# A change to a kernel

A Trainium2 kernel in raw Bass. Each change is traced through the code before it is run; then its result is given, and at the end why.

## The inputs

The reference program's inputs, by name, type and shape:

~~~text
L0_attn_x: float32 [4, 2048, 512]
L0_attn_wq: float32 [512, 512]
L0_attn_wk: float32 [512, 512]
L0_attn_wv: float32 [512, 512]
L0_attn_wo: float32 [512, 512]
L0_ffn_Wq: float32 [512, 512]
L0_ffn_bq: float32 [512]
L0_ffn_Wk: float32 [512, 512]
L0_ffn_bk: float32 [512]
L0_ffn_Wv: float32 [512, 512]
L0_ffn_bv: float32 [512]
L0_ffn_Wp: float32 [512, 512]
L0_ffn_bp: float32 [512]
L0_ffn_Wr: float32 [15, 512]
L0_ffn_br: float32 [15]
L0_ffn_Ws: float32 [2, 512]
L0_ffn_bs: float32 [2]
L0_ffn_temperature: float32 [16, 1, 1]
L0_ffn_query_embedding: float32 [16, 1, 32]
~~~

## The kernel

This version passes the check below. Parts that the changes do not touch are left out, as marked.

~~~python
from contextlib import ExitStack
import concourse.bass as bass
from concourse import mybir
F32 = mybir.dt.float32
F32R = mybir.dt.float32r
I32 = mybir.dt.int32
ALU = mybir.AluOpType
ACT = mybir.ActivationFunctionType
AX = mybir.AxisListType
P = 128
B, S, D, H, HD = 4, 2048, 512, 16, 32
HG = P // HD
NG = H // HG
KC = D // P
TT = S // P
CH = 2
NCH = TT // CH
CT = CH * P
LC = 4
NLC = TT // LC
QN = 512
NQ = S // QN
FT = 4
NF = TT // FT
W6 = 6 * P
NR, NS = 15, 2
NGATE = NR + NS + 1
TOP = 3
DVE_SUMS = TT - 1 + TT // 2
POOL_SUMS = TT // 2
DEN_PARTS = 4
VW = HD + 1
LN_EPS, ATT_EPS = 1e-5, 1e-6
SHIFT = 65.0
BOUND2 = (2 * SHIFT) ** 2
def f32(ap):
    return ap.bitcast(F32)
def build(nc, x_d, w6_d, wop_d, wg_d, bqkv_d, bp_d, bg_d, temp_d, qe_d, out_d):
    o1_d = nc.dram_tensor("o1_scratch", [B, S, D], F32, kind="Internal").ap()
    hT_d = nc.dram_tensor("hT_scratch", [B, D, S], F32, kind="Internal").ap()
    with ExitStack() as ctx:
        def sem(name):
            return ctx.enter_context(nc.semaphore(name))
        counted = []
        def counter(name, ahead=0):
            counted.append((sem(name), 1 + ahead))
            return counted[-1][0]
        KB = 1024
        cursor = [17 * KB]
        def at(name, shape, dt, off):
            return nc.alloc_sbuf_tensor_at(name, shape, dt, offset=off)
        def sb(name, shape, dt):
            n = 4
            for d in shape[1:]:
                n *= d
            off = cursor[0]
            cursor[0] += (n + 31) // 32 * 32
            return at(name, shape, dt, off)
        xT = sb("xT", [P, KC, S], F32)
        kaug = sb("kaug", [P, HG, S], F32R)
        qaug = sb("qaug", [P, HG, S], F32R)
        w_hi = sb("w_hi", [P, KC, W6], F32R)
        w_lo = sb("w_lo", [P, KC, W6], F32R)
# ... lines 64 to 104 left out
        NZ = NR + NS + TOP
# ... lines 106 to 115 left out
        r1 = cursor[0]
# ... lines 117 to 120 left out
        qk = at("qk", [P, 2, CH, P], F32, r1 + 24 * KB)
        sq = at("sq", [P, CH, P], F32, r1 + 26 * KB)
        ksq = at("ksq", [P, CH, P], F32, r1 + 27 * KB)
        qh = at("qh", [P, CH, P], F32, r1 + 28 * KB)
        ex = at("ex", [P, LC, 2 * P], F32, r1)
        phi = at("phi", [P, LC, 2 * P], F32, r1 + 4 * KB)
        qkT = at("qkT", [P, LC, 2, P], F32, r1 + 8 * KB)
        v1 = at("v1", [P, LC, HG, VW], F32, r1 + 12 * KB)
        o1 = at("o1", [P, LC, P], F32, r1 + 12 * KB + 2112)
        kvm = at("kvm", [P, LC, HG, VW], F32, r1)
        c2 = r1 + 12 * KB + 2112 + 2048
        qbd = at("qbd", [P, LC, HG, P], F32, c2)
        am = at("am", [P, LC, HG, P], F32, c2 + 8 * KB)
        hT_out = [at(f"hT_out{s}", [P, QN], F32, c2 + (16 + 2 * s) * KB) for s in range(2)]
        r1_end = c2 + 20 * KB
        w_raw = at("w_raw", [P, KC, W6], F32, r1)
        wop_raw = at("wop_raw", [P, 2, KC, D], F32, r1 + 12 * KB)
        acc_pool = at("acc_pool", [P, 2, QN], F32, r1 + 28 * KB)
        hT_in = at("hT_in", [P, KC, FT * P], F32, r1)
        x_in = [at(f"x_in{s}", [P, LC, D], F32, r1 + (12 + s * 8) * KB) for s in range(2)]
        o1_in = at("o1_in", [P, FT, D], F32, r1 + 28 * KB)
        scan_q = at("scan_q", [P, P], F32R, r1)
        scan_m = at("scan_m", [P, P], F32, r1 + KB)
        r2 = (r1_end + 31) // 32 * 32
        lin = at("lin", [P, TT, 3 * P], F32, r2)
        prob = [[at(f"prob{t}{p}", [P, 2, QN], F32, r2 + (t * 2 + p) * 4 * KB) for p in range(2)] for t in range(2)]
        acc = [at(f"acc{p}", [P, 2, QN], F32, r2 + 16 * KB + p * 4 * KB) for p in range(2)]
        hT_hi1 = at("hT_hi1", [P, KC, FT * P], F32R, r2)
        hT_lo1 = at("hT_lo1", [P, KC, FT * P], F32R, r2 + 8 * KB)
        y = [at("y0", [P, FT, D], F32, r2 + 16 * KB), v[:].rearrange("p t (a n) -> p t a n", a=1).rearrange(
            "p (j r) a n -> p j (r a n)", j=FT)]
        assert r2 + 24 * KB <= nc.sbuf_usable_end, (r2 + 24 * KB, nc.sbuf_usable_end)
        wop_hi = kaug[:, 0:2, :].rearrange("p a (k n) -> p a k n", k=KC)
        wop_lo = kaug[:, 2:4, :].rearrange("p a (k n) -> p a k n", k=KC)
        hT_hi = [qaug[:, 0, :].rearrange("p (k n) -> p k n", k=KC), hT_hi1[:]]
        hT_lo = [qaug[:, 1, :].rearrange("p (k n) -> p k n", k=KC), hT_lo1[:]]
        oT_hi = qaug[:, 2, :].rearrange("p (k n) -> p k n", k=KC)
        oT_lo = qaug[:, 3, :].rearrange("p (k n) -> p k n", k=KC)
        low = ctx.enter_context(nc.psum_tensor("low", [P, 4, 512], F32))
        high = ctx.enter_context(nc.psum_tensor("high", [P, 4, 512], F32))
        flat = [t[:, i, :] for t in (low, high) for i in range(4)]
        places = [low[:, 0:2, :], low[:, 2:4, :], high[:, 0:2, :]]
# ... lines 163 to 173 left out
        w_loaded, w_split, w_hi_done = counter("w_loaded"), counter("w_split"), counter("w_hi_done")
# ... lines 175 to 191 left out
        summed, pool_summed = counter("summed"), counter("pool_summed")
        out_kept, den_done, rden_done, h_done = counter("out_kept"), counter("den_done"), counter("rden_done"), counter("h_done")
        hT_stored = [counter(f"hT_stored{s}") for s in range(2)]
        wop_loaded, wop_hi_done, wop_done = counter("wop_loaded"), counter("wop_hi_done"), counter("wop_done")
        hT_loaded, o1_loaded, xr_loaded = counter("hT_loaded"), counter("o1_loaded"), counter("xr_loaded")
        hT_hi_done, hT_done = counter("hT_hi_done"), counter("hT_done")
# ... lines 198 to 200 left out
        f_dve, yz_done, y_done = counter("f_dve"), counter("yz_done", FT), counter("y_done")
        y_biased = counter("y_biased")
        y_stored = [counter(f"y_stored{s}") for s in range(2)]
        NCONST = 5
        POOL_CONST = 8
        DVE_CONST = 16
        L_STEPS, SET_STEPS, G_STEPS, BOUND_STEPS, C_STEPS, F_STEPS = 2, 5, 6, 3, 10, 13
        dve_order = [(kt, p) for kt in range(1, TT) for p in range(2) if p == 0 or kt % 2]
        DVE_AT = {kp: i + 1 for i, kp in enumerate(dve_order)} | {(0, 0): 1}
        assert len(dve_order) == DVE_SUMS
        UNITS = 2 * TT
        def place(u, s):
            return (u + s * (UNITS % 3)) % 3
        def unit_before(n, u, s):
            if u >= 3:
                return n * UNITS + (u - 3) + 1
            return n * UNITS - UNITS + max(w for w in range(UNITS) if place(w, 1 - s) == place(u, s)) + 1
        def settle(eng):
            eng.sem_inc(settled, 1)
        block = ctx.enter_context(nc.Block())
        @block.sync
        def _(sp):
            sp.dma_start(w_raw[:], w6_d[0]).then_inc(w_loaded, 16)
            sp.dma_start(bias_g[:], bqkv_d[0].partition_broadcast(P)).then_inc(w_loaded, 16)
            for dst, src in (
# ... lines 226 to 234 left out
            def load_x(lb, batch, t, s):
                sp.wait_ge(xT_turned, (lb * NF + t - 1) * LC + LC + 1)
                sp.dma_start(x_in[s][:], x_d[batch, bass.ds(t * (LC * P), LC * P), :].rearrange(
                    "o (t p) d -> p (o t) d", p=P)).then_inc(x_loaded[s], 16)
# ... lines 239 to 241 left out
            with sp.Fori(0, B) as b:
                with sp.Fori(0, NG) as g:
# ... lines 244 to 252 left out
                    sp.wait_ge(scored, ig * (NQ * UNITS) + 1 + 1)
                    sp.dma_start(w_raw[:], w6_d[bass.ds((g + 1) % NG, 1)].rearrange("o p k n -> p (o k) n")).then_inc(
                        w_loaded, 16)
                    sp.dma_start(bias_g[:], bqkv_d[bass.ds((g + 1) % NG, 1), :].rearrange(
                        "o n -> (o n)").partition_broadcast(P)).then_inc(w_loaded, 16)
                    def store_h(i, s):
                        sp.wait_ge(h_done, ig * NQ + i * 2 + (s + 1) + 1)
                        sp.dma_start(hT_d[bass.ds(b, 1), bass.ds(g * P, P), bass.ds(i * (2 * QN) + s * QN, QN)].rearrange(
                            "o p n -> (o p) n"), hT_out[s][:]).then_inc(hT_stored[s], 16)
                    with sp.Fori(0, NQ // 2 - 1) as i:
                        store_h(i, 0)
                        store_h(i, 1)
                    store_h(NQ // 2 - 1, 0)
                sp.dma_start(wop_raw[:], wop_d).then_inc(wop_loaded, 16)
                def load(f, s, half):
                    n = b * NF + f
                    sp.wait_ge(hT_done, n + 1)
                    settle(sp)
                    sp.dma_start(hT_in[:], hT_d[bass.ds(b, 1), :, bass.ds(f * (FT * P), FT * P)].rearrange(
                        "o (k p) n -> p (o k) n", p=P)).then_inc(hT_loaded, 16)
                    sp.wait_ge(o1_turned, n * FT + 1)
                    sp.wait_ge(hT_stored[1], (b + 1) * (16 * NG * NQ // 2) + 1)
                    sp.dma_start(o1_in[:], o1_d[bass.ds(b, 1), bass.ds(f * (FT * P), FT * P), :].rearrange(
                        "o (t p) d -> p (o t) d", p=P)).then_inc(o1_loaded, 16)
                    sp.wait_ge(wop_done, (b + 1) * 2 + 1)
                    load_x(b + 1, bass.ds((b + 1) % B, 1), f, s)
                    sp.wait_ge(y_stored[s], (b * (NF // 2) + half) * 16 + 1)
                    sp.dma_start(y[s][:], x_d[bass.ds(b, 1), bass.ds(f * (FT * P), FT * P), :].rearrange(
                        "o (t p) d -> p (o t) d", p=P)).then_inc(xr_loaded, 16)
                def store(f, s):
                    sp.wait_ge(y_done, (b * NF + f) * FT + FT + 1)
                    sp.dma_start(out_d[bass.ds(b, 1), bass.ds(f * (FT * P), FT * P), :].rearrange(
                        "o (t p) d -> p (o t) d", p=P), y[s][:]).then_inc(y_stored[s], 16)
                sp.wait_ge(w_split, (b + 1) * NG + 1 + 1)
# ... lines 287 to 304 left out
        def _(pool):
# ... lines 306 to 309 left out
            g.memset(minus_half[:], -0.5).then_inc(pool_const, 1)
            pool.wait_ge(pool_const, 4)
            g.affine_select(out=ident[:], in_=ident[:], compare_op=ALU.not_equal, fill=1.0, base=0,
                            pattern=[[-1, P]], channel_multiplier=1).then_inc(pool_const, 1)
            g.affine_select(out=causal[:], in_=causal[:], compare_op=ALU.is_ge, fill=0.0, base=0,
                            pattern=[[1, P]], channel_multiplier=-1).then_inc(pool_const, 1)
            g.affine_select(out=headmask[:], in_=headmask[:], compare_op=ALU.is_ge, fill=0.0, base=0,
                            pattern=[[-HD, HG]], channel_multiplier=1).then_inc(pool_const, 1)
            pool.wait_ge(pool_const, 7)
            g.affine_select(out=headmask[:], in_=headmask[:], compare_op=ALU.is_ge, fill=0.0, base=HD - 1,
                            pattern=[[HD, HG]], channel_multiplier=-1).then_inc(pool_const, 1)
            def split_weights(n, k):
                if k == 0:
                    pool.wait_ge(w_loaded, n * 32 + 32 + 1)
                    settle(pool)
                g.tensor_copy(w_hi[:, k], w_raw[:, k]).then_inc(w_hi_done, 1)
                pool.wait_ge(w_hi_done, n * KC + (k + 1) + 1)
                ins = g.tensor_tensor(w_lo[:, k], w_raw[:, k], f32(w_hi[:, k]), ALU.subtract)
                if k == KC - 1:
                    ins.then_inc(w_split, 1)
            def rstd_of(lb, t):
                pool.wait_ge(ln_stats, lb * NF + t + 1 + 1)
                g.tensor_tensor(rstd[:], rstd[:], minus_half[:].rearrange("p a b -> p (a b)")[:, 0:LC],
                                ALU.pow).then_inc(ln_rstd, 1)
            for k in range(KC):
                split_weights(0, k)
            with pool.Fori(0, NF) as t:
                rstd_of(0, t)
            with pool.Fori(0, B) as b:
                with pool.Fori(0, NG) as gr:
                    ig = b * NG + gr
                    with pool.Fori(0, NCH) as c:
                        n = ig * NCH + c
                        pool.wait_ge(ss_ready, n + 1 + 1)
                        g.tensor_tensor(rn[:], ss[:], minus_half[:], ALU.pow).then_inc(rn_ready, 1)
                    def divide(q, s):
                        pool.wait_ge(rden_done, (ig * NQ + q) * DEN_PARTS + DEN_PARTS + 1)
                        g.tensor_tensor(hT_out[s][:], hT_out[s][:], rden[:], ALU.mult).then_inc(h_done, 1)
                    def sums(q, s, first, pieces):
                        n = ig * NQ + q
                        pool.wait_ge(den_done, n + 1)
                        for m in range(POOL_SUMS):
                            pool.wait_ge(exped, n * UNITS + (4 * m + 2) + 1)
                            if m == 0:
                                settle(pool)
                                g.tensor_copy(acc_pool[:], prob[0][1][:]).then_inc(pool_summed, 1)
                            else:
                                pool.wait_ge(pool_summed, n * POOL_SUMS + m + 1)
                                g.tensor_tensor(acc_pool[:], acc_pool[:], prob[0][1][:], ALU.add).then_inc(pool_summed, 1)
                            if m == 4 and not first:
                                divide(q - 1, 1 - s)
                            if m in (3, 6) and pieces:
                                split_weights(ig + 1, pieces.pop(0))
                    sums(0, 0, True, [0, 1])
                    with pool.Fori(0, NQ // 2 - 1) as i:
                        sums(i * 2 + 1, 1, False, [])
                        sums(i * 2 + 2, 0, False, [])
                    sums(NQ - 1, 1, False, [2, 3])
                    divide(NQ - 1, 1)
                pool.wait_ge(h_done, (b + 1) * (NG * NQ) + 1)
                settle(pool)
                with pool.Fori(0, NF // 2) as i:
                    for s in range(2):
                        f = i * 2 + s
                        n = b * NF + f
                        pool.wait_ge(hT_loaded, n * 16 + 16 + 1)
                        pool.wait_ge(yz_done, (n - 1) * FT + FT + 1)
                        settle(pool)
                        g.tensor_copy(hT_hi[s], hT_in[:]).then_inc(hT_hi_done, 1)
                        pool.wait_ge(hT_hi_done, n + 1 + 1)
                        g.tensor_tensor(hT_lo[s], hT_in[:], f32(hT_hi[s]), ALU.subtract).then_inc(hT_done, 1)
                        pool.wait_ge(xr_loaded, n * 16 + 16 + 1)
                        g.tensor_tensor(y[s][:], y[s][:], bp[:].unsqueeze(1).broadcast_to([P, FT, D]), ALU.add
                                        ).then_inc(y_biased, 1)
                        rstd_of(b + 1, f)
        @block.scalar
        def _(act):
# ... lines 387 to 392 left out
            def keep_x(lb, t, j):
                n = (lb * NF + t) * LC + j
                act.wait_ge(xT_turned, n + 1 + LC + 1)
                settle(act)
                s_.activation(xT[:, :, bass.ds(t * (LC * P) + j * P, P)], flat[3].rearrange("p (k n) -> p k n", k=KC),
                              ACT.Copy).then_inc(xT_kept, 1)
# ... lines 399 to 401 left out
            with act.Fori(0, B) as b:
                with act.Fori(0, NG) as g:
                    ig = b * NG + g
                    def part_x(c, s):
                        s_.activation(xs_hi[s][:], xT[:, :, bass.ds(c * CT, CT)], ACT.Copy).then_inc(xs_hi_done, 1)
                    def keep_q(c):
                        n = ig * NCH + c
                        for j in range(CH):
                            act.wait_ge(q_turned, n * CH + (j + 1) + 1)
                            settle(act)
                            s_.activation(qaug[:, :, bass.ds(c * CT + j * P, P)],
                                          flat[4 + j].rearrange("p (h n) -> p h n", h=HG),
                                          ACT.Copy).then_inc(q_kept, 1)
                    def chunk(c, s, first, last):
                        n = ig * NCH + c
                        if not last:
# ... lines 418 to 474 left out
                    act.wait_ge(o1_ready, (ig + 1) * (2 * NLC) + 1)
                    def exps(q, s, first=False):
                        n = ig * NQ + q
                        for kt in range(TT):
                            for p in range(2):
                                act.wait_ge(scored, n * UNITS + (2 * kt + p + 1) + 1)
                                back, n0 = (kt - 2, n) if kt >= 2 else (kt - 2 + TT, n - 1)
                                if kt >= 2 or not first:
                                    if p == 0:
                                        act.wait_ge(weighted, n0 * TT + (back + 1) + 1)
                                    if p == 1 and kt % 2 == 0:
                                        act.wait_ge(pool_summed, n0 * POOL_SUMS + (back // 2 + 1) + 1)
                                    else:
                                        act.wait_ge(summed, n0 * DVE_SUMS + DVE_AT[back, p] + 1)
                                s_.activation(prob[kt % 2][p][:], places[place(2 * kt + p, s)], ACT.Exp,
                                              bias=neg_shift[:, 0:1]).then_inc(exped, 1)
# ... lines 491 to 496 left out
                    act.dma_start(hT_d[bass.ds(b, 1), bass.ds(g * P, P), S - QN:S].rearrange("o p n -> (o p) n"),
                                  hT_out[(NQ - 1) % 2][:]).then_inc(hT_stored[(NQ - 1) % 2], 16)
                act.wait_ge(wop_loaded, b * 16 + 16 + 1)
                for a in range(2):
                    s_.activation(wop_hi[:, a], wop_raw[:, a], ACT.Copy).then_inc(wop_hi_done, 1)
                with act.Fori(0, NF) as f:
                    n = b * NF + f
                    def keep_o(j):
                        act.wait_ge(o1_turned, n * FT + (j + 1) + 1)
                        act.wait_ge(yz_done, (n - 1) * FT + (j + 1) + FT + 1)
                        s_.activation(oT_hi[:, :, j * P:(j + 1) * P], flat[j % 2].rearrange("p (k n) -> p k n", k=KC),
                                      ACT.Copy).then_inc(oT_hi_done, 1)
# ... lines 509 to 521 left out
        def _(pe):
            t_ = nc.tensor
            pe.wait_ge(pool_const, POOL_CONST)
            pe.wait_ge(dve_const, DVE_CONST + 1)
            def parts(out, hi, lo, whi, wlo, open_group=True):
                for k in range(KC):
                    t_.matmul(out, hi(k), whi(k), start=(k == 0 and open_group), stop=False)
                    t_.matmul(out, hi(k), wlo(k), start=False, stop=False)
                    last = t_.matmul(out, lo(k), whi(k), start=False, stop=(k == KC - 1))
                return last
            def turn_x(lb, t, s, j):
                n = (lb * NF + t) * LC + j
                if j == 0:
                    pe.wait_ge(ln_done, lb * NF + t + 1 + 1)
                pe.wait_ge(xT_kept, n + 1)
                for k in range(KC):
                    last = t_.transpose(flat[3][:, k * P:(k + 1) * P], x_in[s][:, j, k * P:(k + 1) * P], ident[:])
                last.then_inc(xT_turned, 1)
# ... lines 540 to 543 left out
            with pe.Fori(0, B) as b:
                with pe.Fori(0, NG) as g:
# ... lines 546 to 555 left out
                    def project(c, s):
                        n = ig * NCH + c
                        pe.wait_ge(xs_done, n + 1 + 1)
                        for j in range(CH):
# ... lines 560 to 569 left out
                            last.then_inc(proj_done, 1)
                    def turn(c, first):
                        n = ig * NCH + c
                        for what, cat, done, kept, turned, b0 in (
                            ("k", k_cat, k_cat_done, k_kept, k_turned, 6), ("q", q_cat, q_cat_done, q_kept, q_turned, 4)):
                            pe.wait_ge(done, n + 1 + 1)
                            if first and what == "k":
                                pe.wait_ge(bias_ready, ig + 1 + 1)
                            pe.wait_ge(kept, n * CH + 1)
                            for j in range(CH):
                                for h in range(HG):
                                    last = t_.transpose(flat[b0 + j][:, h * P:(h + 1) * P], f32(cat[:, j, h, :]), ident[:])
                                last.then_inc(turned, 1)
# ... lines 583 to 599 left out
                    with pe.Fori(0, NLC) as c:
# ... lines 601 to 611 left out
                        for t in range(LC):
                            t_.matmul(flat[6 + t // 3][:, (t % 3) * HG * VW:(t % 3 + 1) * HG * VW], phi[:, t, P:2 * P],
                                      v1[:, t].rearrange("p h e -> p (h e)"), start=True, stop=True).then_inc(kv_done, 1)
                        for t in range(LC):
                            pe.wait_ge(qbd_ready, m * LC + (t + 1) + 1)
                            pe.wait_ge(am_ready, m * LC + 1)
                            t_.matmul(flat[2 + t], qkT[:, t, 1, :], qbd[:, t].rearrange("p h n -> p (h n)"),
                                      start=True, stop=True).then_inc(at_done, 1)
                        pe.wait_ge(state_ready, m + 1 + 1)
                        for t in range(LC):
# ... lines 622 to 648 left out
                    settle(pe)
                    def score(q, s, u, first=False):
                        kt, p = u // 2, u % 2
                        if u >= 3 or not first:
                            pe.wait_ge(exped, unit_before(ig * NQ + q, u, s) + 1)
                        for a in range(2):
                            h = 2 * p + a
                            last = t_.matmul(places[place(u, s)][:, a, :], kaug[:, h, kt * P:(kt + 1) * P],
                                             qaug[:, h, bass.ds(q * QN, QN)], start=True, stop=True)
                        last.then_inc(scored, 1)
                    def weigh(q, kt):
                        pe.wait_ge(exped, (ig * NQ + q) * UNITS + (2 * kt + 2) + 1)
                        for h in range(HG):
                            last = t_.matmul(out_bank[h * HD:(h + 1) * HD, :], v[:, kt, h * HD:(h + 1) * HD],
                                             prob[kt % 2][h // 2][:, h % 2, :], start=(kt == 0), stop=(kt == TT - 1))
                        last.then_inc(weighted, 1)
                    def total(q):
                        n = ig * NQ + q
                        pe.wait_ge(summed, (n + 1) * DVE_SUMS + 1)
                        pe.wait_ge(pool_summed, (n + 1) * POOL_SUMS + 1)
                        pe.wait_ge(rden_done, n * DEN_PARTS + 1)
                        for i in range(2):
                            for h in range(i * 2, HG):
                                last = t_.matmul(den_bank[h * HD:(h + 1) * HD, :], ones32[:],
                                                 (acc_pool if i else acc[h // 2])[:, h % 2, :],
                                                 start=(i == 0), stop=(i == 1 or h < 2))
                        last.then_inc(den_done, 1)
                    def attend(q, s, first=False, last=False):
                        for kt in range(TT):
                            for u in (2 * kt + 2, 2 * kt + 3):
                                if u < UNITS:
                                    score(q, s, u, first)
                                elif not last:
                                    score(q + 1, 1 - s, u - UNITS)
                            if kt == 0 and not first:
                                total(q - 1)
                                pe.wait_ge(out_kept, ig * NQ + q + 1)
                            weigh(q, kt)
                    for u in range(2):
                        score(0, 0, u, first=True)
                    attend(0, 0, first=True)
                    with pe.Fori(0, NQ // 2 - 1) as i:
                        attend(i * 2 + 1, 1)
                        attend(i * 2 + 2, 0)
                    attend(NQ - 1, 1, last=True)
                    total(NQ - 1)
                pe.wait_ge(h_done, (b + 1) * (NG * NQ) + 1)
                settle(pe)
                with pe.Fori(0, NF // 2) as i:
                    for s in range(2):
                        f = i * 2 + s
                        n = b * NF + f
                        def turn_o(j):
                            if j == 0:
                                pe.wait_ge(o1_loaded, n * 16 + 16 + 1)
                            pe.wait_ge(oT_done, n * FT + max(j - 1, 0) + 1)
                            for k in range(KC):
                                last = t_.transpose(flat[j % 2][:, k * P:(k + 1) * P], o1_in[:, j, k * P:(k + 1) * P], ident[:])
                            last.then_inc(o1_turned, 1)
                        def out_o(j):
                            r = slice(j * P, (j + 1) * P)
                            pe.wait_ge(oT_done, n * FT + (j + 1) + 1)
                            pe.wait_ge(y_done, n * FT + max(j - 1, 0) + 1)
                            parts(flat[4 + j % 2], lambda k: oT_hi[:, k, r], lambda k: oT_lo[:, k, r],
                                  lambda k: wop_hi[:, 0, k, :], lambda k: wop_lo[:, 0, k, :])
                        def out_h(j):
                            r = slice(j * P, (j + 1) * P)
                            parts(flat[6 + j % 2], lambda k: hT_hi[s][:, k, r], lambda k: hT_lo[s][:, k, r],
                                  lambda k: wop_hi[:, 1, k, :], lambda k: wop_lo[:, 1, k, :]).then_inc(yz_done, 1)
# ... lines 718 to 721 left out
                        parts(flat[2][0:NGATE, :], lambda k: wg_hi[:, k, :], lambda k: wg_lo[:, k, :],
                              lambda k: hT_hi[s][:, k, :], lambda k: hT_lo[s][:, k, :]).then_inc(gateT_done, 1)
                        pe.wait_ge(wop_done, (b + 1) * 2 + 1)
                        out_o(0)
                        out_h(0)
# ... lines 727 to 745 left out
        def _(dve):
            v_ = nc.vector
            def linker(sem_, base):
                count = [0]
                def link(ins):
                    count[0] += 1
                    ins.then_inc(sem_, 1)
                    dve.wait_ge(sem_, base + count[0] + 1)
                    return count[0]
                return link
# ... lines 756 to 777 left out
            def normalise(lb, t, s, half):
# ... lines 779 to 789 left out
                assert link(ins) == L_STEPS
                v_.tensor_scalar(rstd[:], mv[:, :, 1], LN_EPS, None, ALU.add).then_inc(ln_stats, 1)
                dve.wait_ge(ln_rstd, n + 1 + 1)
                for j in range(LC):
                    ins = v_.tensor_scalar(xt[:, j, :], xt[:, j, :], mv[:, j, 0:1], rstd[:, j:j + 1],
                                           ALU.subtract, ALU.mult)
                ins.then_inc(ln_done, 1)
            def sum_x(lb, t):
                dve.wait_ge(xT_kept, (lb * NF + t) * LC + LC + 1)
                settle(dve)
                v_.tensor_reduce(xpart[:, :, bass.ds(t, 1)].rearrange("p k o -> p (k o)"),
                                 xT[:, :, bass.ds(t * (LC * P), LC * P)], AX.X, ALU.add).then_inc(xpart_done, 1)
            with dve.Fori(0, NF // 2) as i:
                for s in range(2):
                    normalise(0, i * 2 + s, s, i)
                    sum_x(0, i * 2 + s)
            with dve.Fori(0, B) as b:
# ... lines 807 to 812 left out
                with dve.Fori(0, NG) as g:
# ... lines 814 to 824 left out
                    dve.wait_ge(kmean_done, ig + 1 + 1)
                    v_.tensor_tensor(kmean_b[:], flat[6][:, 0:P], bias_g[:, P:2 * P], ALU.add).then_inc(bias_ready, 1)
                    dve.wait_ge(bias_ready, ig + 1 + 1)
                    assert link(v_.tensor_tensor(bias_g[:, P:2 * P], bias_g[:, P:2 * P], kmean_b[:], ALU.subtract)
                                ) == SET_STEPS
                    def part_x(c, s):
                        dve.wait_ge(xs_hi_done, ig * NCH + c + 1 + 1)
                        v_.tensor_tensor(xs_lo[s][:], xT[:, :, bass.ds(c * CT, CT)], f32(xs_hi[s][:]),
                                         ALU.subtract).then_inc(xs_done, 1)
                    def keep_k(c):
                        n = ig * NCH + c
                        for j in range(CH):
                            dve.wait_ge(k_turned, n * CH + (j + 1) + 1)
                            settle(dve)
                            v_.tensor_copy(kaug[:, :, bass.ds(c * CT + j * P, P)],
                                           flat[6 + j].rearrange("p (h n) -> p h n", h=HG)).then_inc(k_kept, 1)
                    def chunk(c, s, first, last):
                        n = ig * NCH + c
                        link = linker(g_dve, n * G_STEPS)
# ... lines 844 to 846 left out
                        for j in range(CH):
# ... lines 848 to 850 left out
                            if j == CH - 1:
                                ins.then_inc(qk_kept, 1)
                            v_.tensor_tensor(v[:, bass.ds(c * CH + j, 1), :].rearrange("p o n -> p (o n)"),
                                             flat[2 * j][:, 2 * P:3 * P], bias_g[:, 2 * P:3 * P],
                                             ALU.add).then_inc(projA_kept, 1)
                        if not first:
                            keep_k(c - 1)
# ... lines 858 to 865 left out
                        v_.tensor_tensor(k_cat[:, :, :, 2 * HD:3 * HD], qk[:, 1].rearrange("p c (h e) -> p c h e", h=HG),
                                         f32(k_cat[:, :, :, 0:HD]), ALU.subtract).then_inc(k_cat_done, 1)
                        dve.wait_ge(rn_ready, n + 1 + 1)
                        link(v_.tensor_tensor(rnt[:], rn[:], tsc_g[:].unsqueeze(1).broadcast_to([P, CH, HG]), ALU.mult))
# ... lines 870 to 872 left out
                        v_.tensor_tensor(qh[:], qh[:], et_g[:].unsqueeze(1).broadcast_to([P, CH, P]),
                                         ALU.add).then_inc(qh_ready, 1)
                        dve.wait_ge(cat_hi, n * 2 + 2 + 1)
                        v_.tensor_tensor(q_cat[:, :, :, HD:2 * HD], qh[:].rearrange("p c (h e) -> p c h e", h=HG),
                                         f32(q_cat[:, :, :, 0:HD]), ALU.subtract).then_inc(q_cat_done, 1)
                    part_x(0, 0)
                    chunk(0, 0, True, False)
# ... lines 880 to 891 left out
                    assert link(v_.tensor_reduce(bound1[:], flat[2][0:1, 0:P], AX.X, ALU.max)) == BOUND_STEPS
                    v_.tensor_scalar(flag[:], bound1[:], BOUND2, None, ALU.is_gt).then_inc(flag_ready, 1)
                    dve.wait_ge(projB_kept, (ig + 1) * TT + 1)
                    dve.wait_ge(q_kept, (ig + 1) * TT + 1)
# ... lines 896 to 900 left out
                    with dve.Fori(0, NLC) as c:
                        m = ig * NLC + c
                        link = linker(c_dve, m * C_STEPS)
                        raw = lin[:, bass.ds(c * LC, LC), 0:2 * P]
                        v_.tensor_scalar(ex[:], raw, 0.0, None, ALU.min).then_inc(neg_part, 1)
                        dve.wait_ge(kv_done, m * LC + 1)
                        dve.wait_ge(exp_part, m + 1 + 1)
                        v_.scalar_tensor_tensor(phi[:], raw, 0.0, ex[:], ALU.max, ALU.add).then_inc(phi_ready, 1)
                        dve.wait_ge(num_done, m * LC + 1)
                        link(v_.tensor_copy(state[:, 0], state[:, LC]))
# ... lines 911 to 921 left out
                        for t in range(LC):
                            ins = v_.tensor_tensor(state[:, t + 1], state[:, t], kvm[:, t], ALU.add)
                            if t == LC - 1:
                                ins.then_inc(state_ready, 1)
                            else:
                                link(ins)
# ... lines 928 to 947 left out
                    with dve.If(wide):
                        dve.wait_ge(o1_stored, (ig + 1) * (16 * NLC) + 1)
                        v_.memset(scan_m[:], 0.0)
                        with dve.Fori(0, HG * TT) as r:
# ... lines 952 to 954 left out
                            dve.wait_ge(scan_reduced, n + 1 + 1)
                            v_.tensor_scalar(scan_m[:, 3 * HD:3 * HD + 1], rowmax[:], -1.0, SHIFT, ALU.mult, ALU.add
                                             ).then_inc(scan_max, 1)
                            dve.wait_ge(scan_turned, n + 1 + 1)
                            settle(dve)
                            v_.tensor_copy(qaug[3 * HD:3 * HD + 1, :, :].rearrange("p h n -> p (h n)")[:, bass.ds(r * P, P)],
                                           flat[4][3 * HD:3 * HD + 1, 0:P]).then_inc(scan_row, 1)
                    with dve.Else():
                        dve.sem_inc(scan_reduced, HG * TT)
                        dve.sem_inc(scan_max, HG * TT)
                        dve.sem_inc(scan_row, HG * TT)
                    def sums(kt, n):
                        for p in range(2):
                            if (kt, p) in dve_order:
                                dve.wait_ge(exped, n * UNITS + (2 * kt + p + 1) + 1)
                                if kt > 1 + p:
                                    dve.wait_ge(summed, n * DVE_SUMS + DVE_AT[kt - 1 - p, p] + 1)
                                if kt == 1 and p == 1:
                                    settle(dve)
                                    v_.tensor_copy(acc[p][:], prob[1][p][:]).then_inc(summed, 1)
                                else:
                                    v_.tensor_tensor(acc[p][:], prob[0][p][:] if kt == 1 else acc[p][:], prob[kt % 2][p][:],
                                                     ALU.add).then_inc(summed, 1)
                    def keep_out(q, s, half):
                        dve.wait_ge(hT_stored[s], (ig * (NQ // 2) + half) * 16 + 1)
                        dve.wait_ge(weighted, (ig * NQ + q) * TT + TT + 1)
                        settle(dve)
                        v_.tensor_copy(hT_out[s][:], out_bank).then_inc(out_kept, 1)
                    def invert(q, part):
                        n = ig * NQ + q
                        cols = slice(part * QN // DEN_PARTS, (part + 1) * QN // DEN_PARTS)
                        dve.wait_ge(den_done, n + 1 + 1)
                        dve.wait_ge(h_done, n + 1)
                        v_.reciprocal(rden[:, cols], den_bank[:, cols]).then_inc(rden_done, 1)
                    def attend(q, s, half, first=False):
                        n = ig * NQ + q
                        dve.wait_ge(den_done, n + 1)
                        for kt in range(1, TT):
                            sums(kt, n)
                            if kt % 2 == 0 and kt // 2 <= DEN_PARTS and not first:
                                invert(q - 1, kt // 2 - 1)
                        keep_out(q, s, half)
                    attend(0, 0, 0, first=True)
                    with dve.Fori(0, NQ // 2 - 1) as i:
                        attend(i * 2 + 1, 1, i)
                        attend(i * 2 + 2, 0, i + 1)
                    attend(NQ - 1, 1, NQ // 2 - 1)
                    for part in range(DEN_PARTS):
                        invert(NQ - 1, part)
                for a in range(2):
                    dve.wait_ge(wop_hi_done, b * 2 + a + 1 + 1)
                    v_.tensor_tensor(wop_lo[:, a], wop_raw[:, a], f32(wop_hi[:, a]), ALU.subtract).then_inc(wop_done, 1)
                with dve.Fori(0, NF // 2) as i:
                    for s in range(2):
# ... lines 1009 to 1011 left out
                        def split_o(j):
                            dve.wait_ge(oT_hi_done, n * FT + (j + 1) + 1)
                            v_.tensor_tensor(oT_lo[:, :, j * P:(j + 1) * P], flat[j % 2].rearrange("p (k n) -> p k n", k=KC),
                                             f32(oT_hi[:, :, j * P:(j + 1) * P]), ALU.subtract).then_inc(oT_done, 1)
                        def add_y(j):
                            dve.wait_ge(yz_done, n * FT + (j + 1) + FT + 1)
                            steps = link(v_.tensor_tensor(y[s][:, j, :], flat[4 + j % 2], y[s][:, j, :], ALU.add))
                            v_.scalar_tensor_tensor(y[s][:, j, :], flat[6 + j % 2], gain[:, j:j + 1], y[s][:, j, :],
                                                    ALU.mult, ALU.add).then_inc(y_done, 1)
                            return steps
                        split_o(0)
# ... lines 1023 to 1035 left out
                        v_.tensor_tensor(z[:, :, NR + NS:NZ], top8[:, :, 0:TOP], top8[:, :, 0:1].broadcast_to([P, FT, TOP]),
                                         ALU.subtract).then_inc(gate_z, 1)
                        dve.wait_ge(gate_exp, n + 1 + 1)
                        v_.tensor_reduce(zsum[:, :, 0], z[:, :, 0:NR], AX.X, ALU.add)
# ... lines 1040 to 1058 left out
def kernel(**inputs):
# ... lines 1060 to 1065 left out
    def rows(w):
        return w.reshape(KC, P, -1).transpose(1, 0, 2)
# ... lines 1068 to 1081 left out
    args = [nc.dram_tensor(k, v.shape, mb.dt.from_np(v.dtype), kind="ExternalInput").ap() for k, v in arrays.items()]
    args.append(nc.dram_tensor("out", (B, S, D), mb.dt.float32, kind="ExternalOutput").ap())
# ... lines 1084 to 1087 left out
~~~

## The check

Each version is built for the chip and then run in the instruction-level simulator with its race detector on. The run must end, and the outputs must be finite and agree with the reference within bounds. A version can fail by a data race, a semaphore race, a deadlock, NaN or inf, wrong values, a read of memory that it has not written, or a refusal by the build. The simulator fills memory that was never written with NaN and refuses most reads of bytes that still belong to an earlier tile.

## Change 1, to the kernel above

~~~diff
--- before.py
+++ after.py
@@ -134,8 +134,6 @@
         hT_out = [at(f"hT_out{s}", [P, QN], F32, c2 + (16 + 2 * s) * KB) for s in range(2)]
         r1_end = c2 + 20 * KB
         w_raw = at("w_raw", [P, KC, W6], F32, r1)
-        wop_raw = at("wop_raw", [P, 2, KC, D], F32, r1 + 12 * KB)
-        acc_pool = at("acc_pool", [P, 2, QN], F32, r1 + 28 * KB)
         hT_in = at("hT_in", [P, KC, FT * P], F32, r1)
         x_in = [at(f"x_in{s}", [P, LC, D], F32, r1 + (12 + s * 8) * KB) for s in range(2)]
         o1_in = at("o1_in", [P, FT, D], F32, r1 + 28 * KB)
@@ -144,12 +142,15 @@
         r2 = (r1_end + 31) // 32 * 32
         lin = at("lin", [P, TT, 3 * P], F32, r2)
         prob = [[at(f"prob{t}{p}", [P, 2, QN], F32, r2 + (t * 2 + p) * 4 * KB) for p in range(2)] for t in range(2)]
-        acc = [at(f"acc{p}", [P, 2, QN], F32, r2 + 16 * KB + p * 4 * KB) for p in range(2)]
+        acc = [[at(f"acc{s}{p}", [P, 2, QN], F32, (r2 + 16 * KB, r1 + 12 * KB)[s] + p * 4 * KB) for p in range(2)]
+               for s in range(2)]
+        acc_pool = [at(f"acc_pool{s}", [P, 2, QN], F32, r1 + (28 - 8 * s) * KB) for s in range(2)]
         hT_hi1 = at("hT_hi1", [P, KC, FT * P], F32R, r2)
         hT_lo1 = at("hT_lo1", [P, KC, FT * P], F32R, r2 + 8 * KB)
         y = [at("y0", [P, FT, D], F32, r2 + 16 * KB), v[:].rearrange("p t (a n) -> p t a n", a=1).rearrange(
             "p (j r) a n -> p j (r a n)", j=FT)]
         assert r2 + 24 * KB <= nc.sbuf_usable_end, (r2 + 24 * KB, nc.sbuf_usable_end)
+        wop_raw = xT[:, 0:2, :].rearrange("p a (k n) -> p a k n", k=KC)
         wop_hi = kaug[:, 0:2, :].rearrange("p a (k n) -> p a k n", k=KC)
         wop_lo = kaug[:, 2:4, :].rearrange("p a (k n) -> p a k n", k=KC)
         hT_hi = [qaug[:, 0, :].rearrange("p (k n) -> p k n", k=KC), hT_hi1[:]]
@@ -207,7 +208,7 @@
         L_STEPS, SET_STEPS, G_STEPS, BOUND_STEPS, C_STEPS, F_STEPS = 2, 5, 6, 3, 10, 13
         dve_order = [(kt, p) for kt in range(1, TT) for p in range(2) if p == 0 or kt % 2]
         DVE_AT = {kp: i + 1 for i, kp in enumerate(dve_order)} | {(0, 0): 1}
-        assert len(dve_order) == DVE_SUMS
+        assert len(dve_order) == DVE_SUMS and POOL_SUMS == 2 * KC
         UNITS = 2 * TT
         def place(u, s):
             return (u + s * (UNITS % 3)) % 3
@@ -263,7 +264,7 @@
                         store_h(i, 0)
                         store_h(i, 1)
                     store_h(NQ // 2 - 1, 0)
-                sp.dma_start(wop_raw[:], wop_d).then_inc(wop_loaded, 16)
+                sp.dma_start(wop_raw, wop_d).then_inc(wop_loaded, 16)
                 def load(f, s, half):
                     n = b * NF + f
                     sp.wait_ge(hT_done, n + 1)
@@ -274,7 +275,6 @@
                     sp.wait_ge(hT_stored[1], (b + 1) * (16 * NG * NQ // 2) + 1)
                     sp.dma_start(o1_in[:], o1_d[bass.ds(b, 1), bass.ds(f * (FT * P), FT * P), :].rearrange(
                         "o (t p) d -> p (o t) d", p=P)).then_inc(o1_loaded, 16)
-                    sp.wait_ge(wop_done, (b + 1) * 2 + 1)
                     load_x(b + 1, bass.ds((b + 1) % B, 1), f, s)
                     sp.wait_ge(y_stored[s], (b * (NF // 2) + half) * 16 + 1)
                     sp.dma_start(y[s][:], x_d[bass.ds(b, 1), bass.ds(f * (FT * P), FT * P), :].rearrange(
@@ -318,21 +318,27 @@
             pool.wait_ge(pool_const, 7)
             g.affine_select(out=headmask[:], in_=headmask[:], compare_op=ALU.is_ge, fill=0.0, base=HD - 1,
                             pattern=[[HD, HG]], channel_multiplier=-1).then_inc(pool_const, 1)
-            def split_weights(n, k):
-                if k == 0:
+            HW6 = W6 // 2
+            def round_weights(n, i):
+                if i == 0:
                     pool.wait_ge(w_loaded, n * 32 + 32 + 1)
                     settle(pool)
-                g.tensor_copy(w_hi[:, k], w_raw[:, k]).then_inc(w_hi_done, 1)
-                pool.wait_ge(w_hi_done, n * KC + (k + 1) + 1)
-                ins = g.tensor_tensor(w_lo[:, k], w_raw[:, k], f32(w_hi[:, k]), ALU.subtract)
-                if k == KC - 1:
+                r = slice(i % 2 * HW6, (i % 2 + 1) * HW6)
+                g.tensor_copy(w_hi[:, i // 2, r], w_raw[:, i // 2, r]).then_inc(w_hi_done, 1)
+            def rest_of_weights(n, i):
+                r = slice(i % 2 * HW6, (i % 2 + 1) * HW6)
+                pool.wait_ge(w_hi_done, n * (2 * KC) + (i + 1) + 1)
+                ins = g.tensor_tensor(w_lo[:, i // 2, r], w_raw[:, i // 2, r], f32(w_hi[:, i // 2, r]), ALU.subtract)
+                if i == 2 * KC - 1:
                     ins.then_inc(w_split, 1)
             def rstd_of(lb, t):
                 pool.wait_ge(ln_stats, lb * NF + t + 1 + 1)
                 g.tensor_tensor(rstd[:], rstd[:], minus_half[:].rearrange("p a b -> p (a b)")[:, 0:LC],
                                 ALU.pow).then_inc(ln_rstd, 1)
-            for k in range(KC):
-                split_weights(0, k)
+            for i in range(2 * KC):
+                round_weights(0, i)
+            for i in range(2 * KC):
+                rest_of_weights(0, i)
             with pool.Fori(0, NF) as t:
                 rstd_of(0, t)
             with pool.Fori(0, B) as b:
@@ -342,30 +348,32 @@
                         n = ig * NCH + c
                         pool.wait_ge(ss_ready, n + 1 + 1)
                         g.tensor_tensor(rn[:], ss[:], minus_half[:], ALU.pow).then_inc(rn_ready, 1)
-                    def divide(q, s):
+                    def scale(q, s):
                         pool.wait_ge(rden_done, (ig * NQ + q) * DEN_PARTS + DEN_PARTS + 1)
                         g.tensor_tensor(hT_out[s][:], hT_out[s][:], rden[:], ALU.mult).then_inc(h_done, 1)
-                    def sums(q, s, first, pieces):
+                    def sums(q, s, first=False, split=None):
                         n = ig * NQ + q
-                        pool.wait_ge(den_done, n + 1)
+                        if not first:
+                            pool.wait_ge(den_done, n)
                         for m in range(POOL_SUMS):
                             pool.wait_ge(exped, n * UNITS + (4 * m + 2) + 1)
                             if m == 0:
                                 settle(pool)
-                                g.tensor_copy(acc_pool[:], prob[0][1][:]).then_inc(pool_summed, 1)
+                                g.tensor_copy(acc_pool[s][:], prob[0][1][:]).then_inc(pool_summed, 1)
                             else:
                                 pool.wait_ge(pool_summed, n * POOL_SUMS + m + 1)
-                                g.tensor_tensor(acc_pool[:], acc_pool[:], prob[0][1][:], ALU.add).then_inc(pool_summed, 1)
+                                g.tensor_tensor(acc_pool[s][:], acc_pool[s][:], prob[0][1][:], ALU.add
+                                                ).then_inc(pool_summed, 1)
+                            if split:
+                                split(ig + 1, m)
                             if m == 4 and not first:
-                                divide(q - 1, 1 - s)
-                            if m in (3, 6) and pieces:
-                                split_weights(ig + 1, pieces.pop(0))
-                    sums(0, 0, True, [0, 1])
+                                scale(q - 1, 1 - s)
+                    sums(0, 0, first=True, split=round_weights)
                     with pool.Fori(0, NQ // 2 - 1) as i:
-                        sums(i * 2 + 1, 1, False, [])
-                        sums(i * 2 + 2, 0, False, [])
-                    sums(NQ - 1, 1, False, [2, 3])
-                    divide(NQ - 1, 1)
+                        sums(i * 2 + 1, 1)
+                        sums(i * 2 + 2, 0)
+                    sums(NQ - 1, 1, split=rest_of_weights)
+                    scale(NQ - 1, 1)
                 pool.wait_ge(h_done, (b + 1) * (NG * NQ) + 1)
                 settle(pool)
                 with pool.Fori(0, NF // 2) as i:
@@ -662,7 +670,7 @@
                             last = t_.matmul(out_bank[h * HD:(h + 1) * HD, :], v[:, kt, h * HD:(h + 1) * HD],
                                              prob[kt % 2][h // 2][:, h % 2, :], start=(kt == 0), stop=(kt == TT - 1))
                         last.then_inc(weighted, 1)
-                    def total(q):
+                    def total(q, s):
                         n = ig * NQ + q
                         pe.wait_ge(summed, (n + 1) * DVE_SUMS + 1)
                         pe.wait_ge(pool_summed, (n + 1) * POOL_SUMS + 1)
@@ -670,7 +678,7 @@
                         for i in range(2):
                             for h in range(i * 2, HG):
                                 last = t_.matmul(den_bank[h * HD:(h + 1) * HD, :], ones32[:],
-                                                 (acc_pool if i else acc[h // 2])[:, h % 2, :],
+                                                 (acc_pool[s] if i else acc[s][h // 2])[:, h % 2, :],
                                                  start=(i == 0), stop=(i == 1 or h < 2))
                         last.then_inc(den_done, 1)
                     def attend(q, s, first=False, last=False):
@@ -681,7 +689,7 @@
                                 elif not last:
                                     score(q + 1, 1 - s, u - UNITS)
                             if kt == 0 and not first:
-                                total(q - 1)
+                                total(q - 1, 1 - s)
                                 pe.wait_ge(out_kept, ig * NQ + q + 1)
                             weigh(q, kt)
                     for u in range(2):
@@ -691,7 +699,7 @@
                         attend(i * 2 + 1, 1)
                         attend(i * 2 + 2, 0)
                     attend(NQ - 1, 1, last=True)
-                    total(NQ - 1)
+                    total(NQ - 1, 1)
                 pe.wait_ge(h_done, (b + 1) * (NG * NQ) + 1)
                 settle(pe)
                 with pe.Fori(0, NF // 2) as i:
@@ -963,7 +971,7 @@
                         dve.sem_inc(scan_reduced, HG * TT)
                         dve.sem_inc(scan_max, HG * TT)
                         dve.sem_inc(scan_row, HG * TT)
-                    def sums(kt, n):
+                    def sums(kt, n, s):
                         for p in range(2):
                             if (kt, p) in dve_order:
                                 dve.wait_ge(exped, n * UNITS + (2 * kt + p + 1) + 1)
@@ -971,9 +979,9 @@
                                     dve.wait_ge(summed, n * DVE_SUMS + DVE_AT[kt - 1 - p, p] + 1)
                                 if kt == 1 and p == 1:
                                     settle(dve)
-                                    v_.tensor_copy(acc[p][:], prob[1][p][:]).then_inc(summed, 1)
+                                    v_.tensor_copy(acc[s][p][:], prob[1][p][:]).then_inc(summed, 1)
                                 else:
-                                    v_.tensor_tensor(acc[p][:], prob[0][p][:] if kt == 1 else acc[p][:], prob[kt % 2][p][:],
+                                    v_.tensor_tensor(acc[s][p][:], prob[0][p][:] if kt == 1 else acc[s][p][:], prob[kt % 2][p][:],
                                                      ALU.add).then_inc(summed, 1)
                     def keep_out(q, s, half):
                         dve.wait_ge(hT_stored[s], (ig * (NQ // 2) + half) * 16 + 1)
@@ -988,9 +996,10 @@
                         v_.reciprocal(rden[:, cols], den_bank[:, cols]).then_inc(rden_done, 1)
                     def attend(q, s, half, first=False):
                         n = ig * NQ + q
-                        dve.wait_ge(den_done, n + 1)
+                        if not first:
+                            dve.wait_ge(den_done, n)
                         for kt in range(1, TT):
-                            sums(kt, n)
+                            sums(kt, n, s)
                             if kt % 2 == 0 and kt // 2 <= DEN_PARTS and not first:
                                 invert(q - 1, kt // 2 - 1)
                         keep_out(q, s, half)
~~~

### Trace

1. Hunks, in order.
 - Layout: the fixed `wop_raw` and `acc_pool` go. `acc` becomes `acc[s][p]`, with s=1 at r1+12 KB. `acc_pool[s]` sits at r1+28 KB and r1+20 KB. `wop_raw` becomes a view of `xT[:, 0:2, :]`.
 - Assert: adds `POOL_SUMS == 2 * KC`.
 - SP: loads `wop_raw` into `xT`, and the `wop_done` wait before `load_x` goes.
 - Pool: `split_weights` becomes `round_weights` and `rest_of_weights`, eight half pieces each, on `w_hi_done`.
 - Pool sums: waits on `den_done` one total earlier, uses `acc_pool[s]`, runs rounding in q=0 and remainders in q=3. `divide` is renamed `scale`.
 - PE: `total(q, s)` reads the buffers of s.
 - DVE: `sums` takes s, and `attend` waits for `den_done` n, not n+1.

2. Names, shapes, constants. TT=16, so POOL_SUMS=8 and 2*KC=8; the assert holds. `xT[:, 0:2, :]` has 2*2048 elements per partition, which is 2*4*512, the shape `[P, 2, KC, D]`. The DMA takes `wop_raw` as an AP, and `wop_raw[:, a]` still works for ACT and DVE. HW6=384, and `w_hi[:, i // 2, r]` covers every k and both halves for i=0..7. Names `acc00`..`acc11`, `acc_pool0`, `acc_pool1` are distinct. All operands are SBUF, so Pool stays legal.

3. Bytes above r1. `w_raw` is 0..12288. `acc[1]` is 12288..20480. `acc_pool[1]` is 20480..24576. `acc_pool[0]` is 28672..32768. `hT_out0` starts at c2+16 KB = 16448+16384 = 32832. So no two buffers live in attention overlap. The total does not grow. `acc[1]` lies over `v1`, `o1` (14400..16448), part of `qbd`, and `x_in[0]`. `acc_pool[1]` lies over `qbd` and `x_in[1]`.

4. Is `acc[1]` overwritten while `total` reads it? Write n = ig*NQ+q, with counters starting at 1. `dve.wait_ge(den_done, n)` needs n-1 totals, through global n-2. For q=2, s=0, total(0) is done; for q=3, s=1, total(1) is done. Those are exactly the last readers of the same s. q=0 has no wait: buffer 0 was last read by total(2) of the group before, and DVE has passed `invert(NQ - 1, part)`, which waits `den_done` for total(3). Pool's q=0 follows `scale(NQ - 1, 1)`, which needs four `rden_done` parts, hence total(3). Closed.

5. Does the looser wait upset `total`, `den_bank`, `rden` or a count? `total(q-1, 1-s)` waits all `summed` and `pool_summed` of q-1 and `rden_done` of q-2. PE's calls match: attend(1,1) reads buffer 0, attend(2,0) buffer 1, and the end `total(NQ - 1, 1)` buffer 1. `invert` still waits `den_done` n+1+1 and `h_done` n+1. Apart from SP's starting increment, DVE and Pool each alone increment their sum counters, in order, so early increments for q cannot stand for q-1. Closed.

6. Deadlock? In attend(q) PE scores units 2 and 3, then runs total(q-1). That needs DVE sums of q-1, which precede `keep_out`, and Pool's eight sums. Pool's m=4 for q-1 waits four inverts of q-2, issued by DVE at kt=2,4,6,8 of q-1. DVE at kt=8 needs exps of kt=8, whose p=1 wait is back=6, Pool sum m=3, before `scale`. For kt=10 ACT needs m=4, incremented before `scale`. No cycle. The rounding at q=0, m=0 blocks Pool on `w_loaded`; SP issues that load after the first `scored` increment of the group, without needing Pool. Closed, apart from the SP lines before it that are left out and not changed.

7. Weights. Round at ig=0, q=0 waits `w_loaded` 1*32+32+1, the second load pair. It makes eight increments, taking `w_hi_done` from 9 to 17. `rest_of_weights(1, 0)` waits 8+1+1=10, and i=7 waits 17. The prologue with n=0 waits 2..9. `w_raw` must survive q=0..3: `acc[1]` starts exactly at its end, and no attention buffer touches it. Writing `w_hi` early: PE's projections of this group precede its scores, and Pool has waited on `exped`, so those reads are finished. `w_split` still comes at the last remainder, and `hT_in`, which overlays `w_raw`, is loaded after `sp.wait_ge(w_split, (b + 1) * NG + 1 + 1)`. Closed.

8. First write of `acc[1]` against the linear phase. PE's reads of `v1` and `qbd` precede the scores in PE order; the Trainium skill says matmuls complete in program order, and DVE waits on `exped` of q=1. The last DMA reading `o1` is harder: does DVE know it is finished? The only printed DVE wait on `o1_stored` is in `dve.If(wide)`. The issuing lines (244 to 252) are left out.

9. Following it: in the version that passes, `wop_raw` covered r1+12..28 KB and so also `o1`. Its DMA was issued after printed waits on `h_done` through q=2 only; completion of that store was likely known by then. If SP waits in lines 244 to 252, the chain is SP, then the `w_raw` load, `w_loaded`, Pool at q=0 m=0, Pool's m=1, `pool_summed`, ACT's kt=4 exps, then DVE at q=1. The new `round_weights` wait makes that chain complete in q=0. If another engine waits before attention, `scored` or `exped` carries it. The deciding line is unseen, so a residue of doubt remains.

10. After attention. `load_x` into `x_in` now overwrites `acc[1]` and `acc_pool[1]`, and its `wop_done` wait is gone. Printed before it: `sp.wait_ge(hT_stored[1], (b + 1) * (16 * NG * NQ // 2) + 1)`. That includes ACT's store of q=3, whose source is the scaled `hT_out[1]`; the scale needs `rden_done`, hence `den_done` of total(3), the last reader. The ACT wait before that store is left out but unchanged. In the next group, lin-phase writers come after PE projections that follow total(3).

11. `wop_raw` in `xT`. Loaded after h_done of q=2 in the last group: readers of `xT` (`part_x` on ACT and DVE) finished before the scores. Next writer is `keep_x(b+1, ...)`, which waits `xT_turned`. That follows `turn_x`, which waits `ln_done`; DVE raises it in the F loop, after both `wop_lo` subtractions. ACT's own reads were confirmed by `wop_hi_done`, which DVE waited for. All of `xT` is then rewritten over NF*LC blocks, and `sum_x` waits `xT_kept`. So the removed SP wait guarded only the old overlap with `x_in`. Closed.

12. Weighing. No printed line leads to a failure. The riskiest new access is DVE's `acc[1]` write over `o1`; an SP wait in the left-out lines 244 to 252, carried by `w_loaded` and `pool_summed`, most likely covers it. If it did not, a data race would come first. The forecast is a pass.

Verdict before the run: it passes the check (chance of passing: 86 in 100).

### Result

The version failed with a semaphore race.

~~~text
SemaphoreRace: Pool (I-650) waits for semaphore $118 w_hi_done >= 2, which can be met by SP (I-169) (incremented it to 1), Pool (I-641) (incremented it to 2) and also by Pool (I-641) (incremented it to 2), Pool (I-642) (incremented it to 3), Pool (I-643) (incremented it to 4), Pool (I-644) (incremented it to 5), Pool (I-645) (incremented it to 6), Pool (I-646) (incremented it to 7), Pool (I-647) (incremented it to 8), Pool (I-648) (incremented it to 9): on hardware the wait may pass after either.
~~~

## Trying a fix

The wait is `rest_of_weights(0, 0)`: `n * (2 * KC) + (i + 1) + 1` is 2, meant as SP's starting increment plus the first rounding copy. The prologue now issues all eight `round_weights(0, i)` copies, I-641 to I-648, before it. Their eight increments reach 2 without SP's I-169, as the message's second set does: I-642 onward are ordered neither after the wait nor after that SP increment. The old loop waited after each copy, so every increment was needed. Moving the waits behind all roundings set this off; step 7 checked only values. The waits for 3 to 8 share the slip. A repair must count the complete batch: 9 at n=0, 17 at n=1. That keeps the two separated passes; a wait after each rounding would undo them.

~~~diff
--- before.py
+++ after.py
@@ -328,5 +328,5 @@
             def rest_of_weights(n, i):
                 r = slice(i % 2 * HW6, (i % 2 + 1) * HW6)
-                pool.wait_ge(w_hi_done, n * (2 * KC) + (i + 1) + 1)
+                pool.wait_ge(w_hi_done, (n + 1) * (2 * KC) + 1)
                 ins = g.tensor_tensor(w_lo[:, i // 2, r], w_raw[:, i // 2, r], f32(w_hi[:, i // 2, r]), ALU.subtract)
                 if i == 2 * KC - 1:
~~~

At n=0 the wait for 9 needs SP's increment and all eight copies; none is left over. At each later n, the eight roundings of q=0 precede the first remainder in q=3, and the next batch follows the wait, so no deadlock or excess arises. No bytes move. The remaining risk is a fault hidden behind this one: the early `acc[1]` write over `o1`, whose store wait is unseen, or another reader of `w_hi_done` in left-out lines. Chance of passing: 82 in 100.

The patched version passed the check.

The run confirms that full-batch thresholds pass; the patched version was not run on a chip. The patch cures the fault and keeps both passes, giving up only an overlap in the prologue, where the first remainder now waits for all eight roundings. "would undo them" is false: a wait after each rounding would still leave rounding in q=0 and remainders in q=3. "step 7 checked only values" is false too: it also checked bytes and earlier reads. "A repair must count the complete batch" is too strict: a wait after each rounding, for the count so far, would also make each later increment come after the increments already counted, SP's included.

## Why change 1 failed

For a wait for at least a count that still needs increments, all of 1 as here, an increment left uncounted is safe only when ordered after the wait or after the increments counted; this rule decides the case. Alternating copy and wait in `split_weights` left one Pool increment outstanding.

Chip harm is unclear. The Trainium skill's TensorE page calls GPSIMD strict FIFO per Q7 core; its GPSIMD page completes an instruction when all eight cores are done. Completion in order, hence a harmless wait, can be inferred.

The trace in hindsight. Step 7 went wrong. It counted "The prologue with n=0 waits 2..9" and "i=7 waits 17" and wrote "Closed". For `w_hi_done` it checked only that each threshold matches the running count through the i-th copy. It did not ask whether the increments beyond that count were ordered after the wait or after all the increments counted, SP's starting one included.

Step 5 leans on a similar idea with "in order". For `pool_summed` a firmer reason is printed: the first sum of the next q waits on `exped`, and ACT's kt=0 p=1 exp there waits for the last Pool sum (back=14). In step 12, "No printed line leads to a failure" is false, since the waits in `rest_of_weights` are printed in the diff. That step ranked the `o1` overlap as riskiest and never listed `w_hi_done`. The check reported no fault from that overlap in the patched version.

To carry over. When a change moves waits behind a batch of increments of one semaphore, check for each wait that every increment it does not count is ordered after the wait or after all the increments it counts, a starting one included; a matching running count does not say which increments have arrived.
